# A change to a kernel

A Trainium2 kernel in raw Bass. Each change is traced through the code before it is run; then its result is given, and at the end why.

## The inputs

From the reference program:

~~~python
kernel_name = 'mk_prb_d1_jaxref_r8_3da866'
~~~

The reference program's inputs, by name, type and shape:

~~~text
L0_attn_x: float32 [16, 256, 128]
L0_attn_in_proj_w: float32 [4, 384, 128]
L0_attn_in_proj_b: float32 [4, 384]
L0_attn_out_proj_w: float32 [4, 128, 128]
L0_attn_out_proj_b: float32 [4, 128]
L0_attn_ffn1_w: float32 [4, 512, 128]
L0_attn_ffn1_b: float32 [4, 512]
L0_attn_ffn2_w: float32 [4, 128, 512]
L0_attn_ffn2_b: float32 [4, 128]
L0_attn_ln1_w: float32 [4, 128]
L0_attn_ln1_b: float32 [4, 128]
L0_attn_ln2_w: float32 [4, 128]
L0_attn_ln2_b: float32 [4, 128]
L0_attn_final_w: float32 [128]
L0_attn_final_b: float32 [128]
L0_ffn_router_prob: float32 [4, 256, 4]
L0_ffn_norm_w: float32 [128]
L0_ffn_norm_b: float32 [128]
L0_ffn_q_w: float32 [128, 128]
L0_ffn_q_b: float32 [128]
L0_ffn_k_w: float32 [128, 128]
L0_ffn_k_b: float32 [128]
L0_ffn_v_w: float32 [128, 128]
L0_ffn_v_b: float32 [128]
L0_ffn_o_w: float32 [128, 128]
L0_ffn_o_b: float32 [128]
~~~

## The kernel

This version passes the check below. Parts that the changes do not touch are left out, as marked.

~~~python
from contextlib import ExitStack
import numpy as np
import concourse.bass as bass
from concourse import mybir
F32 = mybir.dt.float32
F32R = mybir.dt.float32r
BF16 = mybir.dt.bfloat16
ALU = mybir.AluOpType
ACT = mybir.ActivationFunctionType
AX = mybir.AxisListType
P = 128
BATCH, T, D = 16, 256, 128
NT = T // P
LAYERS, FF = 4, 512
NF = FF // P
EPS = 1e-5
GROUPS = 4
CH = D // GROUPS
COPIES = 3
PARTS = ((0, 0, 1), (0, 1, 0))
ALIBI_ROW = 96
MAX_ROW = 127
MASKED = -1e30
QUARTER = BATCH // 4
OT_BANK = 2
A_Q, A_K, A_V, A_BV, A_BQ, A_BK, A_LNW, A_LNB, A_COLS = 0, 128, 256, 384, 512, 513, 514, 515, 516
C_O, C_BO, C_W1, C_W2, C_B2, C_LNW, C_LNB, C_B1, C_COLS = 0, 128, 256, 768, 1280, 1408, 1409, 1410, 1414
CF_COLS = 256
class Plan:
    def __init__(self, name, heads, causal, feed_forward, rounds):
        self.name, self.heads, self.causal, self.feed_forward, self.rounds = name, heads, causal, feed_forward, rounds
        self.dh = D // heads
        self.hg = heads // GROUPS
        self.scale = float(np.float32((self.dh if causal else D) ** -0.5))
        self.max_chunks = NT * self.hg // 2
        self.exp_chunks = 3 if causal else 2
        self.slot = 16 if causal else 32
        self.stack_dmas = self.hg + 1
        self.units = 2 * rounds
    def slot_steps(self, s, last_layer):
        def at(names, unit):
            return [(name, unit) for name in names.split()]
# ... lines 43 to 50 left out
        after = [
            at("v v+", s + 1) + at("xt", s + 2),
            at("xt+", s + 2) + at("op", s - 1),
            at("op+", s - 1) + at("qk", s + 2),
            [("pv", s, 0)] + at("qk+", s + 2),
            at("end", s - 2) if last_layer else [],
            at("xn2", s - 1) if ff else [],
# ... lines 58 to 60 left out
            at("negt negt+", s + 1) + [("pv", s, 2)]]
        for k in range(2, 3 * GROUPS):
            g, ch = divmod(k, 3)
            if ch < self.exp_chunks:
# ... lines 65 to 68 left out
        out += at("f1 f1+", s - 1) if ff else []
        out += [("pv", s, GROUPS - 1)] + at("pv+", s) + at("stack+", s + 2)
        return out + (at("store", s - 2) if last_layer else [])
    def steps(self, n, last_layer=False):
        for step, off, *g in self.slot_steps(0, last_layer) + self.slot_steps(1, last_layer):
            u = 2 * n + off
            if not isinstance(n, int) or 0 <= u < self.units:
                yield step, u, off % 2, n + off // 2, g, off
EXPERT = Plan("F", 8, False, False, BATCH // 2)
FIRST_END = (LAYERS - 1) * BATCH // 2 + 1
ENCODER = Plan("L", 16, True, True, LAYERS * BATCH // 2)
class Semaphores:
    def __init__(self, sem, name):
        self.a_stats = sem(f"{name}_a_stats")
        self.a_mv = sem(f"{name}_a_mv")
        self.a_eps = sem(f"{name}_a_eps")
        self.a_rstd = sem(f"{name}_a_rstd")
        self.a_xn = sem(f"{name}_a_xn")
        self.a_xt = sem(f"{name}_a_xt")
        self.a_xnt = sem(f"{name}_a_xnt")
        self.a_mask = sem(f"{name}_a_mask")
        self.a_qk = sem(f"{name}_a_qk")
        self.a_v = sem(f"{name}_a_v")
        self.a_y = sem(f"{name}_a_y")
        self.a_hi = sem(f"{name}_a_hi")
        self.a_lo = sem(f"{name}_a_lo")
        self.a_vst = sem(f"{name}_a_vst")
        self.b_max = sem(f"{name}_b_max")
        self.b_red = sem(f"{name}_b_red")
        self.b_nt = sem(f"{name}_b_nt")
        self.b_negt = sem(f"{name}_b_negt")
        self.b_s = sem(f"{name}_b_s")
        self.b_exp = sem(f"{name}_b_exp")
        self.b_pv = sem(f"{name}_b_pv")
        self.c_ost = sem(f"{name}_c_ost")
        self.c_ot = sem(f"{name}_c_ot")
        self.c_rec = sem(f"{name}_c_rec")
        self.c_attn = sem(f"{name}_c_attn")
        self.c_at = sem(f"{name}_c_at")
# ... lines 108 to 123 left out
        self.c_done = sem(f"{name}_c_done")
        self.wa = sem(f"{name}_wa")
        self.wc = sem(f"{name}_wc")
        self.wa_ok = sem(f"{name}_wa_ok")
        self.wc_ok = sem(f"{name}_wc_ok")
        self.parts = [sem(f"{name}_parts{s}") for s in range(2)]
        self.lo_parts = [sem(f"{name}_lo_parts{s}") for s in range(2)]
        self.stk = [sem(f"{name}_stk{s}") for s in range(2)]
        self.nmax = [sem(f"{name}_nmax{s}") for s in range(2)]
def wait_past(eng, sem, value):
    if isinstance(value, int) and value <= 0:
        return
    eng.wait_ge(sem, value)
def settle(eng, passed):
    eng.sem_inc(passed, 1)
def rounds_of(eng, plan, body):
    body(-1)
    body(0)
    body(1)
    with eng.Fori(2, plan.rounds - 1) as n:
        body(n)
    body(plan.rounds - 1)
    body(plan.rounds)
def encoder_rounds(eng, body):
    body(-1)
    body(0)
    body(1)
    with eng.Fori(2, FIRST_END) as n:
        body(n)
    with eng.Fori(FIRST_END, ENCODER.rounds - 1) as n:
        body(n, last_layer=True)
    body(ENCODER.rounds - 1, last_layer=True)
    body(ENCODER.rounds, last_layer=True)
def build(nc, x_in, wa_l, wc_l, wa_f, wc_f, fin_w, rows_q, rows_k, rows_kf, seg_in, seg_out, out):
    with ExitStack() as ctx:
        def sb(name, shape, dt=F32):
            return ctx.enter_context(nc.sbuf_tensor(name, shape, dt))
        def ps(name, shape):
            return ctx.enter_context(nc.psum_tensor(name, shape, F32))
        def sem(name):
            return ctx.enter_context(nc.semaphore(name))
        state = sb("state", [P, BATCH, NT, D])
        rest = sb("rest", [P, BATCH, NT, D])
        wa = {"F": sb("wa_f", [P, A_COLS]), "L": sb("wa_l", [P, A_COLS])}
        wc = {"F": sb("wc_f", [P, CF_COLS]), "L": sb("wc_l", [P, C_COLS])}
        fin = sb("fin", [P, 2, D])
        seg_rows = sb("seg_rows", [P, T])
        seg_cols = sb("seg_cols", [P, NT, D])
        qbd = {"L": sb("qbd_l", [P, 2, ENCODER.heads, T], F32R), "F": sb("qbd_f", [P, 2, EXPERT.heads, T], F32R)}
        kst = {"L": sb("kst_l", [P, 2, GROUPS, T], F32R), "F": sb("kst_f", [P, 2, GROUPS, T], F32R)}
        probs = sb("probs", [P, GROUPS, 3, 512])
        vst = {"L": sb("vst_l", [P, 2, NT, 2, 8, 32]), "F": sb("vst_f", [P, 2, NT, 1, 8, 32])}
        stats = sb("stats", [P, 3, 2, NT, 6])
        mv = sb("mv", [P, 3, 2, NT, 2])
        veps = sb("veps", [P, 3, 2, NT])
        rstd = sb("rstd", [P, 3, 2, NT])
        stats_all = sb("stats_all", [P, BATCH * NT, 6])
        mv_all = sb("mv_all", [P, BATCH * NT, 2])
        veps_all = sb("veps_all", [P, BATCH * NT])
        rstd_all = sb("rstd_all", [P, BATCH * NT])
        half = sb("half", [P, BATCH * NT])
        xn = sb("xn", [P, 2, 2, NT, D])
        xnt = sb("xnt", [P, 2, 2, T])
        y = sb("y", [P, 2, 2 * T])
        hi = sb("hi", [P, 2, 2 * T], F32R)
        lo = sb("lo", [P, 2, 2 * T], F32R)
        negm = sb("negm", [P, 2, NT, 16])
        negt = sb("negt", [16, 2, NT, P], F32R)
        ost = sb("ost", [P, 2, 2, T])
        rec = sb("rec", [P, 2, 32])
        attn = sb("attn", [P, 2, NT, D])
        attnt = sb("attnt", [P, 2, T])
        xb = sb("xb", [P, 2, NT, D])
        xb2 = sb("xb2", [P, 2, NT, D])
        tmp = sb("tmp", [P, 2, NT, D])
        hid = sb("hid", [P, 2, NF, T])
        fo = sb("fo", [P, 2, NT, D])
        ident = sb("ident", [P, P])
        identb = sb("identb", [P, P], BF16)
# ... lines 203 to 206 left out
        split = {p.name: nc.dram_tensor(f"split_{p.name}", [2, 2, p.hg, COPIES, p.dh, GROUPS * T], F32,
                                        kind="Internal").ap() for p in (EXPERT, ENCODER)}
        dense = [ps("dense0", [P, 512]), ps("dense1", [P, 512])]
        mxp = ps("mxp", [P, 3, 512])
        exp_ps = ps("exp_ps", [P, 2, 512])
# ... lines 212 to 232 left out
        s_store = [sem(f"s_store{s}") for s in range(2)]
        passed_dve, passed_pool, passed_sp = sem("passed_dve"), sem("passed_pool"), sem("passed_sp")
        S = {p.name: Semaphores(sem, p.name) for p in (EXPERT, ENCODER)}
        in_rows = probs[ALIBI_ROW:P, :, :, :].rearrange("p a b c -> p (a b c)")
        k_row, q_row = GROUPS * T, ENCODER.heads * T
        constant = [in_rows[:, 0:k_row], in_rows[:, k_row:2 * k_row], in_rows[:, 2 * k_row:2 * k_row + q_row]]
        block = ctx.enter_context(nc.Block())
        @block.sync
        def _(sp):
            xv = x_in.rearrange("b (t p) d -> p b t d", p=P)
            for k in range(4):
                sp.dma_start(rest[:, 4 * k:4 * k + 4, :, :], xv[:, 4 * k:4 * k + 4, :, :]).then_inc(s_x[k], 16)
            for dst, src in ((wa["F"], wa_f), (wc["F"], wc_f), (fin, fin_w), (seg_rows, seg_in), (seg_cols, seg_out)):
                sp.dma_start(dst[:], src).then_inc(s_w, 16)
            for dst, src in zip(constant, (rows_kf, rows_k, rows_q)):
                sp.dma_start(dst, src).then_inc(s_rows, 16)
            def keep_parts(plan, q, u, r, s):
                wait_past(sp, q.stk[s], 16 * plan.stack_dmas * r)
                settle(sp, passed_sp)
                sp.wait_ge(q.a_hi, u + 1)
                for qk in range(2):
                    for copy in range(COPIES):
                        if PARTS[qk][copy] == 0:
                            dst = split[plan.name][s, qk, :, copy].rearrange("i d (g t) -> i (d g) t", t=T)
                            sp.dma_start(dst, hi[:, s, qk * T:(qk + 1) * T].bitcast(F32)).then_inc(q.parts[s], 16)
            def stack_queries_and_keys(plan, q, u, r, s):
                sc = split[plan.name][s]
                sp.wait_ge(q.parts[s], 16 * 4 * (r + 1))
                settle(sp, passed_sp)
                sp.wait_ge(q.lo_parts[s], 16 * 2 * (r + 1))
                settle(sp, passed_sp)
                wait_past(sp, q.b_s, plan.exp_chunks * GROUPS * (u - 1))
                settle(sp, passed_sp)
                rows = COPIES * plan.dh
                sp.dma_start(kst[plan.name][0:plan.hg * rows, s, :, :].bitcast(F32),
                             sc[1].rearrange("i c d (g t) -> (i c d) g t", t=T)).then_inc(q.stk[s], 16)
                qd = qbd[plan.name][:, s].bitcast(F32).rearrange("p (g i) t -> p g i t", g=GROUPS)
                for i in range(plan.hg):
                    sp.dma_start(qd[i * rows:(i + 1) * rows, :, i, :],
                                 sc[0, i].rearrange("c d (g t) -> (c d) g t", t=T)).then_inc(q.stk[s], 16)
            def share(plan, q, step, u, s, r):
                if step == "qk+":
                    keep_parts(plan, q, u, r, s)
                elif step == "stack+":
                    stack_queries_and_keys(plan, q, u, r, s)
                elif step == "negt+":
                    sp.wait_ge(q.b_negt, u + 1)
                    sp.dma_start(qbd[plan.name][MAX_ROW:MAX_ROW + 1, s, :, :].bitcast(F32),
                                 negt[0:plan.heads, s, :, :].bitcast(F32)).then_inc(q.nmax[s], 16)
            def expert_round(n):
                for step, u, s, r, *_ in EXPERT.steps(n):
                    share(EXPERT, S["F"], step, u, s, r)
            rounds_of(sp, EXPERT, expert_round)
            q, per = S["L"], BATCH // 2
            sp.dma_start(wa["L"][:], wa_l[0]).then_inc(q.wa, 16)
            sp.wait_ge(S["F"].c_done, BATCH)
            sp.wait_ge(q.wa, 16)
            def load_a(layer):
                sp.wait_ge(q.a_vst, BATCH * layer)
                settle(sp, passed_sp)
                sp.dma_start(wa["L"][:], wa_l[layer]).then_inc(q.wa, 16)
                sp.wait_ge(q.wa, 16 * (layer + 1))
                settle(sp, passed_sp)
            def load_c(layer):
                sp.wait_ge(q.c_done, BATCH * (layer + 1))
                settle(sp, passed_sp)
                sp.dma_start(wc["L"][:], wc_l[layer]).then_inc(q.wc, 16)
                sp.wait_ge(q.wc, 16 * (layer + 1))
                settle(sp, passed_sp)
# ... lines 302 to 318 left out
            def layer_rounds(layer, last=False):
                with sp.Fori(1, per - 1) as j:
                    encoder_round(per * layer + j, last_layer=last)
                encoder_round(per * layer + per - 1, last_of=None if last else layer, last_layer=last)
# ... lines 323 to 337 left out
        def _(pool):
# ... lines 339 to 353 left out
            def inverse_deviation_of_quarter(k, count):
                rows_ = slice(k * QUARTER * NT, (k + 1) * QUARTER * NT)
                pool.wait_ge(s_mv, count)
                pool.tensor_scalar(veps_all[:, rows_], mv_all[:, rows_, 1], EPS, None, ALU.add).then_inc(s_eps, 1)
                pool.wait_ge(s_eps, count)
                pool.tensor_tensor(rstd_all[:, rows_], veps_all[:, rows_], half[:, rows_], ALU.pow).then_inc(s_rstd, 1)
            def inverse_deviation(q, stage, u, s):
                k = "AC".index(stage)
                ready, eps, done = (q.a_mv, q.a_eps, q.a_rstd) if stage == "A" else (q.c_mv, q.c_eps, q.c_rstd)
                pool.wait_ge(ready, u + 1)
                settle(pool, passed_pool)
                pool.tensor_scalar(veps[:, k, s, :], mv[:, k, s, :, 1], EPS, None, ALU.add).then_inc(eps, 1)
                pool.wait_ge(eps, u + 1)
                pool.tensor_tensor(rstd[:, k, s, :], veps[:, k, s, :], half[:, 0:NT], ALU.pow).then_inc(done, 1)
            def steps(plan, n, last_layer=False):
                q = S[plan.name]
                for step, u, s, r, g, _ in plan.steps(n, last_layer):
                    if step == "ln":
                        inverse_deviation(q, "A", u, s)
                    elif step == "end":
                        b = u - (LAYERS - 1) * BATCH
                        pool.wait_ge(s_end_mv, b + 1)
                        settle(pool, passed_pool)
                        pool.tensor_scalar(veps[:, 2, s, :], mv[:, 2, s, :, 1], EPS, None, ALU.add).then_inc(s_end_eps, 1)
                        pool.wait_ge(s_end_eps, b + 1)
                        settle(pool, passed_pool)
                        pool.tensor_tensor(rstd[:, 2, s, :], veps[:, 2, s, :], half[:, 0:NT], ALU.pow)\
                            .then_inc(s_end_rstd, 1)
                        bias = fin[:, 1, :].unsqueeze(1).to_broadcast([P, NT, D])
                        pool.tensor_tensor(rest[:, b, :, :], rest[:, b, :, :], bias, ALU.add).then_inc(s_end_rest, 1)
                    elif step == "end+":
                        b = u - (LAYERS - 1) * BATCH
                        weight = fin[:, 0, :].unsqueeze(1).to_broadcast([P, NT, D])
                        pool.wait_ge(s_end_norm, b + 1)
                        settle(pool, passed_pool)
                        pool.tensor_tensor(tmp[:, s, :, :], tmp[:, s, :, :], weight, ALU.mult).then_inc(s_end_scaled, 1)
                        pool.wait_ge(s_end_scaled, b + 1)
                        pool.wait_ge(s_end_rest, b + 1)
                        pool.wait_ge(s_store[s], 16 * (b // 2 + 1))
                        settle(pool, passed_pool)
                        pool.tensor_tensor(fo[:, s, :, :], tmp[:, s, :, :], rest[:, b, :, :], ALU.add).then_inc(s_final, 1)
                    elif step == "qk+":
                        pool.wait_ge(q.a_hi, u + 1)
                        wait_past(pool, q.lo_parts[s], 16 * 2 * r)
                        pool.tensor_tensor(lo[:, s, :], y[:, s, :], hi[:, s, :].bitcast(F32), ALU.subtract)\
                            .then_inc(q.a_lo, 1)
                        wait_past(pool, q.stk[s], 16 * plan.stack_dmas * r)
                        pool.wait_ge(q.a_lo, u + 1)
                        settle(pool, passed_pool)
                        for qk in range(2):
                            dst = split[plan.name][s, qk, :, PARTS[qk].index(1)].rearrange("i d (g t) -> i (d g) t", t=T)
                            pool.dma_start(dst, lo[:, s, qk * T:(qk + 1) * T].bitcast(F32)).then_inc(q.lo_parts[s], 16)
                    elif step == "op":
                        if plan.causal:
                            bt = u % BATCH
                            pool.wait_ge(q.c_done, u + 1)
                            pool.wait_ge(q.wc_ok, u + 1)
                            wait_past(pool, q.c_add, u - 1)
                            settle(pool, passed_pool)
                            for t in range(NT):
                                last = pool.tensor_tensor(xb[:, s, t, :], state[:, bt, t, :], wc["L"][:, C_BO:C_BO + D], ALU.add)
                            last.then_inc(q.c_xb, 1)
                        else:
                            pool.wait_ge(s_norm, u + 1)
                            wait_past(pool, q.c_done, u - 1)
                            settle(pool, passed_pool)
                            pool.tensor_tensor(xb[:, s, :, :], state[:, u, :, :], rest[:, u, :, :], ALU.add)\
                                .then_inc(q.c_xb, 1)
                    elif step == "op+" and plan.feed_forward:
                        inverse_deviation(q, "C", u, s)
                        wait_past(pool, q.c_done, BATCH + u - 1)
                        settle(pool, passed_pool)
                        for t in range(NT):
                            last = pool.tensor_tensor(xb2[:, s, t, :], state[:, u % BATCH, t, :], wc["L"][:, C_B2:C_B2 + D], ALU.add)
                        last.then_inc(q.c_xb2, 1)
            pool.memset(qbd["F"][:].bitcast(F32), 0.0).then_inc(s_zero, 1)
# ... lines 430 to 445 left out
        def _(dve):
            dve.memset(qbd["L"][0:ALIBI_ROW, :, :, :].bitcast(F32), 0.0).then_inc(s_initv, 1)
            def statistics_of_quarter(source, k, count):
                rows_ = range(k * QUARTER * NT, (k + 1) * QUARTER * NT)
                for r in rows_:
                    last = dve.bn_stats(stats_all[:, r, :], source[:, r // NT, r % NT, :])
                last.then_inc(s_stats, 1)
                dve.wait_ge(s_stats, count)
                settle(dve, passed_dve)
                for r in rows_:
                    last = dve.bn_aggr(mv_all[:, r, :], stats_all[:, r, :])
                last.then_inc(s_mv, 1)
            def first_norm(k):
                dve.wait_ge(s_rstd, k + 1)
                for b in range(k * QUARTER, (k + 1) * QUARTER):
                    for t in range(NT):
                        r = b * NT + t
                        last = dve.tensor_scalar(state[:, b, t, :], rest[:, b, t, :], mv_all[:, r, 0:1],
                                                 rstd_all[:, r:r + 1], ALU.subtract, ALU.mult)
                    last.then_inc(s_norm, 1)
            for k in range(4):
                dve.wait_ge(s_x[k], 16)
                settle(dve, passed_dve)
                statistics_of_quarter(rest, k, k + 1)
                if k:
# ... lines 471 to 473 left out
            def statistics(q, stage, u, s, source):
                k = "AC".index(stage)
                done, ready = (q.a_stats, q.a_mv) if stage == "A" else (q.c_stats, q.c_mv)
                settle(dve, passed_dve)
                for t in range(NT):
                    last = dve.bn_stats(stats[:, k, s, t, :], source[:, t, :])
                last.then_inc(done, 1)
                dve.wait_ge(done, u + 1)
                settle(dve, passed_dve)
                for t in range(NT):
                    last = dve.bn_aggr(mv[:, k, s, t, :], stats[:, k, s, t, :])
                last.then_inc(ready, 1)
            def normalise(q, stage, u, s, source):
                k = "AC".index(stage)
                rstd_ready, used, done = (q.a_rstd, q.a_xt, q.a_xn) if stage == "A" else (q.c_rstd, q.c_xt2, q.c_xn2)
                dve.wait_ge(rstd_ready, u + 1)
                wait_past(dve, used, u - 1)
                for t in range(NT):
                    last = dve.tensor_scalar(xn[:, k, s, t, :], source[:, t, :], mv[:, k, s, t, 0:1],
                                             rstd[:, k, s, t:t + 1], ALU.subtract, ALU.mult)
                last.then_inc(done, 1)
            def high_parts(q, u, r, s):
                dve.wait_ge(q.a_y, 2 * (u + 1))
                wait_past(dve, q.parts[s], 16 * 4 * r)
                dve.tensor_copy(hi[:, s, :], y[:, s, :]).then_inc(q.a_hi, 1)
            def place_values(plan, q, u, s):
                dve.wait_ge(q.a_v, u + 1)
                wait_past(dve, q.b_pv, GROUPS * (u - 1))
                bias = wa[plan.name][:, A_BV:A_BV + D]
                halves = 2 if plan.causal else 1
                for h in range(halves):
                    width = D // halves
                    for t in range(NT):
                        i0 = dense[0][:, t * D + h * width:t * D + (h + 1) * width].rearrange("p (h d) -> p h d", d=plan.dh)
                        i1 = bias[:, h * width:(h + 1) * width].rearrange("p (h d) -> p h d", d=plan.dh)
                        o = vst[plan.name][:, s, t, h, :, plan.slot * h:plan.slot * h + plan.dh]
                        last = dve.tensor_tensor(o, i0, i1, ALU.add)
                last.then_inc(q.a_vst, 1)
            def maxima(plan, q, u, s, g, ch):
                c = plan.max_chunks * (GROUPS * u + g) + ch
                qt, pair = ch % NT, ch // NT
                dve.wait_ge(q.b_max, c + 1)
                if g == 0 and ch == 0:
                    wait_past(dve, q.b_nt, u - 1)
                keys = P if plan.causal and qt == 0 else T
                h0 = plan.hg * g + 2 * pair
                dve.tensor_reduce(negm[:, s, qt, h0:h0 + 2],
                                  mxp[:, (plan.max_chunks * g + ch) % 3, :].rearrange("p (h t) -> p h t", h=2)[:, :, 0:keys],
                                  AX.X, ALU.max, negate=True).then_inc(q.b_red, 1)
            def divide_by_sums(plan, q, u, s):
                slots = P // plan.slot * 4
                v = mxp[:, OT_BANK, :].rearrange("p (a c) -> p a c", c=plan.slot)
                dve.wait_ge(q.c_ot, u + 1)
                dve.reciprocal(rec[:, s, 0:slots], v[:, :, plan.dh]).then_inc(q.c_rec, 1)
                dve.wait_ge(q.c_rec, u + 1)
                wait_past(dve, q.c_at, u - 1)
                r = rec[:, s, 0:slots].unsqueeze(2).to_broadcast([P, slots, plan.dh])
                o = attn[:, s, :, :].rearrange("p t (a d) -> p (t a) d", d=plan.dh)
                dve.tensor_tensor(o, v[:, :, 0:plan.dh], r, ALU.mult).then_inc(q.c_attn, 1)
            def steps(plan, n, last_layer=False):
                q = S[plan.name]
                for step, u, s, r, g, _ in plan.steps(n, last_layer):
                    bt = u % BATCH if plan.causal else u
                    if step == "ln":
                        if plan.causal:
                            dve.wait_ge(q.c_done, u + 1)
                        else:
                            dve.wait_ge(s_norm, u + 1)
                        statistics(q, "A", u, s, state[:, bt])
                    elif step == "xn":
                        normalise(q, "A", u, s, state[:, bt])
                    elif step == "xt+" and not plan.causal:
                        dve.wait_ge(q.a_xnt, u + 1)
                        dve.tensor_tensor(xnt[:, 0, s, :], xnt[:, 0, s, :], seg_rows[:], ALU.mult).then_inc(q.a_mask, 1)
                    elif step == "qk+":
                        high_parts(q, u, r, s)
                    elif step == "v+":
                        place_values(plan, q, u, s)
                    elif step == "max":
                        maxima(plan, q, u, s, *g)
                    elif step == "negt+":
                        dve.wait_ge(q.b_nt, u + 1)
                        wait_past(dve, q.nmax[s], 16 * r)
                        dve.tensor_copy(negt[0:plan.heads, s, :, :],
                                        dense[1][0:plan.heads, 0:T].rearrange("p (t c) -> p t c", t=NT))\
                           .then_inc(q.b_negt, 1)
                    elif step == "pv+":
                        dve.wait_ge(q.b_pv, GROUPS * (u + 1))
                        wait_past(dve, q.c_ot, u - 1)
                        dve.tensor_copy(ost[:, s, :, :].rearrange("p r t -> p (r t)"), pvp[:, :]).then_inc(q.c_ost, 1)
                    elif step == "ot+":
                        divide_by_sums(plan, q, u, s)
                    elif step == "at+" and not plan.causal:
                        dve.wait_ge(q.c_at, u + 1)
                        wait_past(dve, q.c_op, u - 1)
                        dve.tensor_tensor(attnt[:, s, :], dense[1][:, 0:T], seg_rows[:], ALU.mult).then_inc(q.c_attnt, 1)
                    elif step == "op+":
                        projected = dense[0][:, 0:T].rearrange("p (t d) -> p t d", t=NT)
                        dve.wait_ge(q.c_op, u + 1)
                        if plan.feed_forward:
                            dve.wait_ge(q.c_xb, u + 1)
                            dve.tensor_tensor(state[:, bt, :, :], projected, xb[:, s, :, :], ALU.add).then_inc(q.c_add, 1)
                            dve.wait_ge(q.c_add, u + 1)
                            statistics(q, "C", u, s, state[:, bt])
                        else:
                            bias = wc["F"][:, C_BO:C_BO + D].unsqueeze(1).to_broadcast([P, NT, D])
                            dve.tensor_tensor(tmp[:, s, :, :], projected, bias, ALU.add).then_inc(q.c_add, 1)
                            dve.wait_ge(q.c_add, u + 1)
                            dve.tensor_tensor(tmp[:, s, :, :], tmp[:, s, :, :], seg_cols[:], ALU.mult).then_inc(q.c_add2, 1)
                            dve.wait_ge(q.c_add2, u + 1)
                            dve.wait_ge(q.c_xb, u + 1)
                            dve.tensor_tensor(rest[:, bt, :, :], tmp[:, s, :, :], xb[:, s, :, :], ALU.add).then_inc(q.c_done, 1)
                    elif step == "end":
                        b = u - (LAYERS - 1) * BATCH
                        dve.wait_ge(q.c_done, BATCH + u + 1)
                        settle(dve, passed_dve)
                        for t in range(NT):
                            last = dve.bn_stats(stats[:, 2, s, t, :], state[:, b, t, :])
# ... lines 592 to 597 left out
                    elif step == "end+":
# ... lines 599 to 601 left out
                        for t in range(NT):
                            last = dve.tensor_scalar(tmp[:, s, t, :], state[:, b, t, :], mv[:, 2, s, t, 0:1],
                                                     rstd[:, 2, s, t:t + 1], ALU.subtract, ALU.mult)
                        last.then_inc(s_end_norm, 1)
                    elif step == "xn2":
                        normalise(q, "C", u, s, state[:, bt])
                    elif step == "f2+":
                        dve.wait_ge(q.c_f2, u + 1)
                        dve.wait_ge(q.c_xb2, u + 1)
                        dve.tensor_tensor(state[:, bt, :, :], dense[0][:, 0:T].rearrange("p (t d) -> p t d", t=NT),
                                          xb2[:, s, :, :], ALU.add).then_inc(q.c_done, 1)
            rounds_of(dve, EXPERT, lambda n: steps(EXPERT, n))
            dve.wait_ge(S["F"].c_done, BATCH)
# ... lines 615 to 617 left out
        def _(act):
            act.wait_ge(s_rows, 16 * 3)
            for s in range(2):
                for stack, source in zip((kst["F"], kst["L"], qbd["L"]), constant):
                    act.activation(stack[ALIBI_ROW:P, s, :, :].rearrange("p h t -> p (h t)"), source, ACT.Copy)                       .then_inc(s_rounded, 1)
            act.wait_ge(s_w, 16 * 5)
            def steps(plan, n):
                q = S[plan.name]
                for step, u, s, r, g, _ in plan.steps(n):
                    if step == "xt+":
                        w = wa[plan.name]
                        act.wait_ge(q.a_xt, u + 1)
                        wait_past(act, q.a_v, u - 1)
                        act.activation(xnt[:, 0, s, :], dense[1][:, 0:T], ACT.Identity, bias=w[:, A_LNB:A_LNB + 1],
                                       scale=w[:, A_LNW:A_LNW + 1]).then_inc(q.a_xnt, 1)
                    elif step == "qk+":
                        w = wa[plan.name]
                        act.wait_ge(q.a_qk, u + 1)
                        wait_past(act, q.a_lo, u - 1)
                        for k, col in enumerate((A_BQ, A_BK)):
                            act.activation(y[:, s, k * T:(k + 1) * T], dense[1][:, k * T:(k + 1) * T], ACT.Identity,
                                           bias=w[:, col:col + 1]).then_inc(q.a_y, 1)
                    elif step == "exp":
                        G, ch = GROUPS * u + g[0], g[1]
                        if ch == 0:
                            wait_past(act, q.b_pv, G - GROUPS + 1)
                        act.wait_ge(q.b_s, plan.exp_chunks * G + ch + 1)
                        act.activation(probs[:, g[0], ch, :], exp_ps[:, (plan.exp_chunks * g[0] + ch) % 2, :], ACT.Exp,
                                       scale=plan.scale).then_inc(q.b_exp, 1)
                    elif step == "at+" and plan.causal:
                        act.wait_ge(q.c_at, u + 1)
                        wait_past(act, q.c_op, u - 1)
                        act.activation(attnt[:, s, :], dense[1][:, 0:T], ACT.Copy).then_inc(q.c_attnt, 1)
                    elif step == "xt2+":
                        w = wc["L"]
                        act.wait_ge(q.c_xt2, u + 1)
                        wait_past(act, q.c_f1, 2 * (u - 1))
                        act.activation(xnt[:, 1, s, :], dense[0][:, 0:T], ACT.Identity, bias=w[:, C_LNB:C_LNB + 1],
                                       scale=w[:, C_LNW:C_LNW + 1]).then_inc(q.c_xn2t, 1)
                    elif step == "f1+":
                        wait_past(act, q.c_f2, u - 1)
                        for f in range(NF):
                            if f % 2 == 0:
                                act.wait_ge(q.c_f1, 2 * u + f // 2 + 1)
                            act.activation(hid[:, s, f, :], dense[f // 2][:, (f % 2) * T:(f % 2 + 1) * T], ACT.Gelu,
                                           bias=wc["L"][:, C_B1 + f:C_B1 + f + 1]).then_inc(q.c_gelu, 1)
            rounds_of(act, EXPERT, lambda n: steps(EXPERT, n))
            act.wait_ge(S["F"].c_done, BATCH)
            rounds_of(act, ENCODER, lambda n: steps(ENCODER, n))
        @block.tensor
        def _(pe):
            def transposes(out_bank, sources, done):
                for k, src in enumerate(sources):
                    width = src.shape[0]
                    last = pe.transpose(out_bank[0:src.shape[1], k * width:(k + 1) * width], src, ident[:, :])
                last.then_inc(done, 1)
            def steps(plan, n, read):
                q = S[plan.name]
                def dense_job(bank, sem, count, unit_offset):
                    if read[bank] is not None:
                        before, per_round, constant = read[bank]
                        pe.wait_ge(before, per_round * n + constant)
                    read[bank] = (sem, 2 * count, count * (unit_offset + 1))
                for step, u, s, r, g, off in plan.steps(n):
                    if step == "xt":
                        if plan.causal:
                            pe.wait_ge(q.wa_ok, n + 2)
                        pe.wait_ge(q.a_xn, u + 1)
                        dense_job(1, q.a_xnt, 1, off)
                        transposes(dense[1], [xn[:, 0, s, t, :] for t in range(NT)], q.a_xt)
                    elif step == "qk":
                        w = wa[plan.name]
                        pe.wait_ge(q.a_xnt if plan.causal else q.a_mask, u + 1)
                        dense_job(1, q.a_y, 2, off)
                        for k, col in enumerate((A_Q, A_K)):
                            last = pe.matmul(dense[1][:, k * T:(k + 1) * T], w[:, col:col + D], xnt[:, 0, s, :],
                                             start=True, stop=True)
                        last.then_inc(q.a_qk, 1)
                    elif step == "v":
                        w = wa[plan.name]
                        dense_job(0, q.a_vst, 1, off)
                        for t in range(NT):
                            last = pe.matmul(dense[0][:, t * D:(t + 1) * D], xnt[:, 0, s, t * P:(t + 1) * P],
                                             w[:, A_V:A_V + D], start=True, stop=True)
                        last.then_inc(q.a_v, 1)
                    elif step == "max":
                        ch = g[1]
                        if g == [0, 0]:
                            pe.wait_ge(q.stk[s], 16 * plan.stack_dmas * (r + 1))
                        k_unit = plan.max_chunks * g[0] + ch
                        bank = k_unit % 3
                        if k_unit >= 3:
                            pe.wait_ge(q.b_red, plan.max_chunks * GROUPS * u + k_unit - 2)
                        if k_unit == OT_BANK:
                            wait_past(pe, q.c_attn, u - 1)
                        qt, pair = ch % NT, ch // NT
                        for k in range(2):
                            h = plan.hg * g[0] + 2 * pair + k
                            last = pe.matmul(mxp[:, bank, k * T:(k + 1) * T],
                                             qbd[plan.name][0:MAX_ROW, s, h, qt * P:(qt + 1) * P],
# ... lines 718 to 724 left out
                    elif step == "negt":
                        pe.wait_ge(q.b_red, GROUPS * plan.max_chunks * (u + 1))
                        dense_job(1, q.b_negt, 1, off)
                        transposes(dense[1], [negm[:, s, t, 0:plan.heads] for t in range(NT)], q.b_nt)
                    elif step == "exp":
                        ch, h0 = g[1], plan.hg * g[0]
                        if g == [0, 0]:
                            pe.wait_ge(q.nmax[s], 16 * (r + 1))
                        bank = (plan.exp_chunks * g[0] + ch) % 2
                        wait_past(pe, q.b_exp, plan.exp_chunks * (GROUPS * u + g[0]) + ch - 1)
                        if not plan.causal:
                            kt, rhs = ch, qbd["F"][:, s, h0:h0 + 2, :]
# ... lines 737 to 748 left out
                    elif step == "pv":
                        G = GROUPS * u + g[0]
# ... lines 751 to 811 left out
            def run(plan):
                read = [None, None]
                def body(n):
                    steps(plan, n, read)
                    for k in range(2):
                        if read[k] is not None:
                            before, per_round, constant = read[k]
                            read[k] = (before, per_round, constant - per_round)
                rounds_of(pe, plan, body)
# ... lines 821 to 827 left out
def constant_rows():
    slopes = (2.0 ** -(2.0 ** -(np.log2(ENCODER.heads) - 3))) ** np.arange(1, ENCODER.heads + 1)
    slopes = slopes.astype(np.float32)
    bias = (slopes[:, None] * np.arange(T, dtype=np.float32)[None] / np.float32(ENCODER.scale)).astype(np.float32)
    high = (bias.view(np.uint32) & np.uint32(0xFFFFF000)).view(np.float32)
    low = bias - high
    n = P - ALIBI_ROW
    rq = np.zeros((n, GROUPS, ENCODER.hg, T), np.float32)
    rk = np.zeros((n, GROUPS, T), np.float32)
    for i in range(ENCODER.hg):
        for part, b in enumerate((high, low)):
            rq[2 * i + part, :, i, :] = 1.0
            rk[2 * i + part] = b[i::ENCODER.hg]
    rk[n - 1] = 1.0
    rkf = np.zeros((n, GROUPS, T), np.float32)
    rkf[n - 1] = 1.0
    return rq.reshape(n, -1), rk.reshape(n, -1), rkf.reshape(n, -1)
def segments():
    experts = 4
    keep = np.arange(D)[:, None] < (D // 2 ** (np.arange(T) // (T // experts)))[None]
    keep = keep.astype(np.float32)
    return keep, np.ascontiguousarray(keep.T.reshape(NT, P, D).transpose(1, 0, 2))
def kernel(**inputs):
    import concourse.bacc as bacc
    from concourse.bass_utils import run_bass_kernel_spmd
    g = {k: np.asarray(v) for k, v in inputs.items()}
    def rows(v):
        return np.broadcast_to(v[None], (P, v.shape[0]))
    head = np.arange(D).reshape(2, 2, 4, ENCODER.dh)
    v_order = head.transpose(1, 0, 2, 3).reshape(-1)
    o_order = head.transpose(0, 2, 1, 3).reshape(-1)
    def by_stack(plan):
        return np.arange(D).reshape(GROUPS, plan.hg, plan.dh).transpose(1, 2, 0).reshape(-1)
    order, order_f = by_stack(ENCODER), by_stack(EXPERT)
    wa, wc = [], []
    for l in range(LAYERS):
        w, b = g["L0_attn_in_proj_w"][l], g["L0_attn_in_proj_b"][l]
        wa.append(np.concatenate([
            w[0:D][order].T, w[D:2 * D][order].T, w[2 * D:][v_order].T, rows(b[2 * D:][v_order]),
            b[0:D][order][:, None], b[D:2 * D][order][:, None], g["L0_attn_ln1_w"][l][:, None], g["L0_attn_ln1_b"][l][:, None]], 1))
        w2 = g["L0_attn_ffn2_w"][l].T.reshape(NF, P, D).transpose(1, 0, 2).reshape(P, -1)
        wc.append(np.concatenate([
            g["L0_attn_out_proj_w"][l].T[o_order], rows(g["L0_attn_out_proj_b"][l]), g["L0_attn_ffn1_w"][l].T, w2,
            rows(g["L0_attn_ffn2_b"][l]), g["L0_attn_ln2_w"][l][:, None], g["L0_attn_ln2_b"][l][:, None],
            g["L0_attn_ffn1_b"][l].reshape(NF, P).T], 1))
    wa_f = np.concatenate([
        g["L0_ffn_q_w"][order_f].T, g["L0_ffn_k_w"][order_f].T, g["L0_ffn_v_w"].T, rows(g["L0_ffn_v_b"]),
        g["L0_ffn_q_b"][order_f][:, None], g["L0_ffn_k_b"][order_f][:, None], g["L0_ffn_norm_w"][:, None], g["L0_ffn_norm_b"][:, None]], 1)
    wc_f = np.concatenate([g["L0_ffn_o_w"].T, rows(g["L0_ffn_o_b"])], 1)
    fin = np.stack([rows(g["L0_attn_final_w"]), rows(g["L0_attn_final_b"])], 1)
    rq, rk, rkf = constant_rows()
    seg_in, seg_out = segments()
    named = {
        "x": g["L0_attn_x"], "wa_l": np.stack(wa), "wc_l": np.stack(wc), "wa_f": wa_f, "wc_f": wc_f, "fin": fin,
        "rows_q": rq, "rows_k": rk, "rows_kf": rkf, "seg_in": seg_in, "seg_out": seg_out}
    nc = bacc.Bacc("TRN2", target_bir_lowering=False, num_devices=1)
    arrays, args = {}, []
    for name, a in named.items():
        a = np.ascontiguousarray(a)
        arrays[f"in_{name}"] = a
        args.append(nc.dram_tensor(f"in_{name}", a.shape, mybir.dt.from_np(a.dtype), kind="ExternalInput").ap())
    result = nc.dram_tensor("out_0", (BATCH, T, D), F32, kind="ExternalOutput").ap()
    build(nc, *args, result)
    r = run_bass_kernel_spmd(nc, [arrays], core_ids=[0])
    return r.results[0]["out_0"]
~~~

## The check

Each version is built for the chip and then run in the instruction-level simulator with its race detector on. The run must end, and the outputs must be finite and agree with the reference within bounds. A version can fail by a data race, a semaphore race, a deadlock, NaN or inf, wrong values, a read of memory that it has not written, or a refusal by the build. The simulator fills memory that was never written with NaN and refuses most reads of bytes that still belong to an earlier tile.

## Change 1, to the kernel above

~~~diff
--- before.py
+++ after.py
@@ -89,7 +89,6 @@
         self.a_mask = sem(f"{name}_a_mask")
         self.a_qk = sem(f"{name}_a_qk")
         self.a_v = sem(f"{name}_a_v")
-        self.a_y = sem(f"{name}_a_y")
         self.a_hi = sem(f"{name}_a_hi")
         self.a_lo = sem(f"{name}_a_lo")
         self.a_vst = sem(f"{name}_a_vst")
@@ -184,7 +183,6 @@
         half = sb("half", [P, BATCH * NT])
         xn = sb("xn", [P, 2, 2, NT, D])
         xnt = sb("xnt", [P, 2, 2, T])
-        y = sb("y", [P, 2, 2 * T])
         hi = sb("hi", [P, 2, 2 * T], F32R)
         lo = sb("lo", [P, 2, 2 * T], F32R)
         negm = sb("negm", [P, 2, NT, 16])
@@ -249,8 +247,8 @@
             def keep_parts(plan, q, u, r, s):
                 wait_past(sp, q.stk[s], 16 * plan.stack_dmas * r)
                 settle(sp, passed_sp)
-                sp.wait_ge(q.a_hi, u + 1)
                 for qk in range(2):
+                    sp.wait_ge(q.a_hi, 2 * u + qk + 1)
                     for copy in range(COPIES):
                         if PARTS[qk][copy] == 0:
                             dst = split[plan.name][s, qk, :, copy].rearrange("i d (g t) -> i (d g) t", t=T)
@@ -393,14 +391,11 @@
                         settle(pool, passed_pool)
                         pool.tensor_tensor(fo[:, s, :, :], tmp[:, s, :, :], rest[:, b, :, :], ALU.add).then_inc(s_final, 1)
                     elif step == "qk+":
-                        pool.wait_ge(q.a_hi, u + 1)
-                        wait_past(pool, q.lo_parts[s], 16 * 2 * r)
-                        pool.tensor_tensor(lo[:, s, :], y[:, s, :], hi[:, s, :].bitcast(F32), ALU.subtract)\
-                            .then_inc(q.a_lo, 1)
                         wait_past(pool, q.stk[s], 16 * plan.stack_dmas * r)
-                        pool.wait_ge(q.a_lo, u + 1)
                         settle(pool, passed_pool)
                         for qk in range(2):
+                            pool.wait_ge(q.a_lo, 2 * u + qk + 1)
+                            settle(pool, passed_pool)
                             dst = split[plan.name][s, qk, :, PARTS[qk].index(1)].rearrange("i d (g t) -> i (d g) t", t=T)
                             pool.dma_start(dst, lo[:, s, qk * T:(qk + 1) * T].bitcast(F32)).then_inc(q.lo_parts[s], 16)
                     elif step == "op":
@@ -492,10 +487,14 @@
                     last = dve.tensor_scalar(xn[:, k, s, t, :], source[:, t, :], mv[:, k, s, t, 0:1],
                                              rstd[:, k, s, t:t + 1], ALU.subtract, ALU.mult)
                 last.then_inc(done, 1)
-            def high_parts(q, u, r, s):
-                dve.wait_ge(q.a_y, 2 * (u + 1))
-                wait_past(dve, q.parts[s], 16 * 4 * r)
-                dve.tensor_copy(hi[:, s, :], y[:, s, :]).then_inc(q.a_hi, 1)
+            def low_parts(plan, q, u, r, s):
+                wait_past(dve, q.lo_parts[s], 16 * 2 * r)
+                settle(dve, passed_dve)
+                for qk, col in enumerate((A_BQ, A_BK)):
+                    dve.wait_ge(q.a_hi, 2 * u + qk + 1)
+                    part = slice(qk * T, (qk + 1) * T)
+                    dve.scalar_tensor_tensor(lo[:, s, part], dense[1][:, part], wa[plan.name][:, col:col + 1],
+                                             hi[:, s, part].bitcast(F32), ALU.add, ALU.subtract).then_inc(q.a_lo, 1)
             def place_values(plan, q, u, s):
                 dve.wait_ge(q.a_v, u + 1)
                 wait_past(dve, q.b_pv, GROUPS * (u - 1))
@@ -546,7 +545,7 @@
                         dve.wait_ge(q.a_xnt, u + 1)
                         dve.tensor_tensor(xnt[:, 0, s, :], xnt[:, 0, s, :], seg_rows[:], ALU.mult).then_inc(q.a_mask, 1)
                     elif step == "qk+":
-                        high_parts(q, u, r, s)
+                        low_parts(plan, q, u, r, s)
                     elif step == "v+":
                         place_values(plan, q, u, s)
                     elif step == "max":
@@ -633,10 +632,11 @@
                     elif step == "qk+":
                         w = wa[plan.name]
                         act.wait_ge(q.a_qk, u + 1)
-                        wait_past(act, q.a_lo, u - 1)
+                        wait_past(act, q.a_lo, 2 * (u - 1))
+                        wait_past(act, q.parts[s], 16 * 4 * r)
                         for k, col in enumerate((A_BQ, A_BK)):
-                            act.activation(y[:, s, k * T:(k + 1) * T], dense[1][:, k * T:(k + 1) * T], ACT.Identity,
-                                           bias=w[:, col:col + 1]).then_inc(q.a_y, 1)
+                            act.activation(hi[:, s, k * T:(k + 1) * T], dense[1][:, k * T:(k + 1) * T], ACT.Identity,
+                                           bias=w[:, col:col + 1]).then_inc(q.a_hi, 1)
                     elif step == "exp":
                         G, ch = GROUPS * u + g[0], g[1]
                         if ch == 0:
@@ -688,7 +688,7 @@
                     elif step == "qk":
                         w = wa[plan.name]
                         pe.wait_ge(q.a_xnt if plan.causal else q.a_mask, u + 1)
-                        dense_job(1, q.a_y, 2, off)
+                        dense_job(1, q.a_lo, 2, off)
                         for k, col in enumerate((A_Q, A_K)):
                             last = pe.matmul(dense[1][:, k * T:(k + 1) * T], w[:, col:col + D], xnt[:, 0, s, :],
                                              start=True, stop=True)
~~~

### Trace

1. The hunks in order.
 - `Semaphores`: `a_y` goes.
 - Buffers: `y` ([P, 2, 512] fp32) goes, so SBUF shrinks.
 - SP `keep_parts`: the one wait `a_hi >= u + 1` becomes `a_hi >= 2 * u + qk + 1` per half.
 - Pool "qk+": the subtraction into `lo` and its waits go. The two DMAs now wait `a_lo >= 2 * u + qk + 1`.
 - DVE: `high_parts` becomes `low_parts`, a `scalar_tensor_tensor` per half from `dense[1]`, `wa` and `hi` into `lo`.
 - DVE "qk+": the call changes.
 - ACT "qk+": it writes `hi` in place of `y`, increments `a_hi` per half, and gains a wait on `parts[s]`.
 - PE "qk": `dense[1]` is released by `a_lo`, two per unit, in place of `a_y`.

2. Removed names. Printed uses of `a_y` were ACT's increment, DVE's wait and PE's `dense_job`, and all three change. Printed uses of `y` were ACT, DVE and Pool, and all three change. Lines 751 to 811 and other parts are left out. What is printed leaves no dangling name.

3. SP counts. For u=0 the waits are `a_hi >= 1` and 2. For u=1 they are 3 and 4. For u=17 they are 35 and 36. ACT increments `a_hi` twice per unit, half 0 first, so value 2u+1 means columns 0:256 of `hi[:, s]` are written and 2u+2 means 256:512. The DMA for `qk` reads exactly `qk * T:(qk + 1) * T`. Counts and slices agree.

4. Is `hi` overwritten while SP's DMAs still read it? Each unit issues four hi DMAs on `parts[s]`: `(0, 0, 1)` has two zeros and `(0, 1, 0)` has two, so 64. ACT waits `parts[s] >= 16 * 4 * r`. At u=2, s=0, r=1 it needs 64, which is unit 0 in full; at u=16, r=8, it needs 512. Full sums are the counts that the Trainium skill's page "DMA: Bandwidth & Descriptors" requires. The next increments on that semaphore come from DMAs behind `a_hi` values that ACT posts after this wait, so they cannot satisfy it early.

5. DVE also reads `hi`. ACT waits `a_lo >= 2 * (u - 1)`. At u=2 this is 2, both halves of unit 0, the previous user of slot 0. At u=3 it is 4, units 0 and 1. The read is closed by `wait_past(act, q.a_lo, 2 * (u - 1))`.

6. Is `lo` overwritten under Pool's DMAs? Pool issues two per unit, 32 on `lo_parts[s]`. DVE waits `16 * 2 * r`: none at r=0, 32 at r=1, 224 at r=7. Pool's next DMAs on that slot need `a_lo` posted after DVE's wait. That closes both the memory and the semaphore question. The DMAs read half `qk` after `a_lo >= 2 * u + qk + 1`, so half 1 is not read before it is written.

7. `split` reuse. Pool still waits `stk[s]` at `16 * plan.stack_dmas * r` before both DMAs, followed by `settle`. SP keeps the same wait. The removed Pool wait on `a_hi` guarded only the `hi` operand of the removed subtraction.

8. Can the new waits cycle? For u=2, ACT needs unit 0's hi DMAs. Those need unit 0's `a_hi` and, at r=0, no `stk`. For u=4, slot 0, ACT needs unit 2's DMAs, which need unit 0's stack DMAs; these in turn need unit 0's parts and low parts. Each of these edges between units goes to an older unit. Within one unit the order is PE `a_qk`, ACT `a_hi`, DVE `a_lo`, then Pool, SP and PE's next bank job. No edge runs back.

9. PE release. `dense_job(1, q.a_lo, 2, off)` stores `(a_lo, 4, 2 * (off + 1))`. With u = 2n + off the next job waits 4n + 2·off + 2 = 2(u+1); after a round the constant falls by 4. The second `a_lo` follows DVE's wait on `a_hi >= 2u + 2`, so ACT's reads are finished too. PE cannot overwrite either half early.

10. Operands of the new instruction. Input 0 is PSUM; the pointer scalar and input 1 are SBUF, all from partition 0. The page "PSUM — Partial Sum Buffer" allows one PSUM tensor input on VectorE, and there is exactly one. The output `lo` is SBUF. The fp32 value of `dense + bias` minus `hi` matches the old `y - hi`, and ACT converts on its write to F32R as it already does for `kst`. Values look right.

11. Is `wa` replaced while DVE reads `A_BQ` or `A_BK`? `load_a(layer)` waits `a_vst >= 16 * layer`. On DVE `low_parts(u)` runs in slot u-2 and `place_values(u)` in slot u-1, so the final `a_vst` of a layer follows its bias reads on the same queue. First reads follow `wa_ok` on PE, then `a_qk`, then `a_hi`. For "F", ACT waits `s_w` at 80 before any `a_hi`. Both directions are closed.

12. Do ACT and DVE use PSUM at the same time? ACT posts `a_hi = 2u + 1` after half 0 and goes straight on to `dense[1][:, 256:512]`, with no wait between the two activations. DVE passes `dve.wait_ge(q.a_hi, 2 * u + qk + 1)` at qk=0 with value 2u+1 and reads `dense[1][:, 0:256]`. `dense[1]` is `ps("dense1", [P, 512])` in fp32: 512 × 4 = 2048 bytes, one bank on all four quadrants.

13. Does disjointness of columns save this? The page "PSUM — Partial Sum Buffer" says no: two engines on one bank and quadrant at once collide, ScalarE reading beside VectorE reading included, even at disjoint columns, and readers can get wrong data. For u=0, `a_hi=1` releases DVE while ACT's second activation, 256 columns long, is running or about to start. Nothing orders that second activation with DVE's half 0. DVE's half 1 waits `a_hi >= 2` and is safe. The same overlap recurs for every unit of both plans.

14. Was this bank protected before? ACT alone read the q/k result from `dense[1]`; DVE and Pool read `y` in SBUF. The SBUF copy kept the second engine off the bank, and it is gone.

15. Weighing. Counts, slot reuse, `wa` lifetime, operand legality and wait cycles all close. One open fault remains: the unordered ACT and DVE reads of bank `dense[1]`, possible from unit 0 on. Two reads change no bytes, so a detector that follows only read-write pairs would let the version through; a bank check would stop it. The forecast is a PSUM bank conflict, with real doubt over read-read detection.

Verdict before the run: it fails with a data race (chance of passing: 42 in 100).

### Result

The version failed with a data race.

~~~text
PsumBankConflict: PSUM bank conflict (core 0): DVE READ(dense1) and the earlier Activation READ(dense1) both use PSUM bank 1, partitions 0-31, and nothing orders them: the earlier instruction is Activation instruction #9 and engine DVE is only synchronized with Activation instructions through #8.
Prior Instruction I-3867 : ACT Activation out=[dt.float32r@hi_set+256:[[1024, 128], [1, 256]]] in=[dt.float32@dense1_set+256:[[512, 128], [1, 256]], dt.float32@wa_f_set+513:[[516, 128], [1, 1]], 1, 0] func=ActivationFunctionType.Identity  update:S[F_a_hi]++1
Current Instruction I-1887 : DVE TensorScalarPtr wait:S[F_a_hi]>=1 out=[dt.float32r@lo_set:[[1024, 128], [1, 256]]] in=[dt.float32@dense1_set:[[512, 128], [1, 256]], dt.float32@wa_f_set+512:[[516, 128], [1, 1]], dt.float32@hi_set:[[1024, 128], [1, 256]]] op0=AluOpType.add reverse0=False op1=AluOpType.subtract reverse1=False apply_transpose=False is_tensor_scalar_addr=False is_scalar_tensor_tensor=True is_tensor_tensor_scan=False negate_second_output=False  update:S[F_a_lo]++1
~~~

## Trying a fix

Steps 12 and 13 found this fault: Activation I-3867 reads `dense1_set+256`, while DVE I-1887, released at `F_a_hi>=1`, reads `dense1_set`, both in bank 1. DVE must wait for both activations, count `2 * (u + 1)`, before its first half; SP's per-half waits touch only SBUF and can stay.

~~~diff
--- before.py
+++ after.py
@@ -491,6 +491,6 @@
                 wait_past(dve, q.lo_parts[s], 16 * 2 * r)
                 settle(dve, passed_dve)
+                dve.wait_ge(q.a_hi, 2 * (u + 1))
                 for qk, col in enumerate((A_BQ, A_BK)):
-                    dve.wait_ge(q.a_hi, 2 * u + qk + 1)
                     part = slice(qk * T, (qk + 1) * T)
                     dve.scalar_tensor_tensor(lo[:, s, part], dense[1][:, part], wa[plan.name][:, col:col + 1],
~~~

ACT posts two counts per unit, so `2 * (u + 1)` is reached only after its second read of `dense[1]`; both DVE instructions follow. PE still waits for both `a_lo` counts before reusing the bank. ACT's second activation needs nothing from DVE's half 0 of that unit, so the later wait adds no cycle, and no buffer changes. The remaining risk is a fault hidden behind the early stop, in left-out code or in the new `lo` path. Chance of passing: 88 in 100.

The patched version passed the check.

The run confirms that waiting for both activations clears the bank conflict; the patched version was not run on a chip. The patch cures the fault and gives up DVE's half 0 beside ACT's half 1. Another place, untried, is a wait for `a_lo >= 2 * u + 1` before ACT's second activation, so the cause's "must wait for both activations" is too strong. The cause's "touch only SBUF" is false: SP's DMAs also write `split`, a DRAM tensor; none touches PSUM.

## Why change 1 failed

The deciding rule, in the message and on the Trainium skill's PSUM page, goes by bank and quadrant: two engines' reads conflict even at disjoint columns. The page measured such pairs raising `PSUM_COLLISION`, mostly with wrong data for the readers. A run on a chip could therefore raise that error and get wrong data if the two overlap (not run).

The trace in hindsight. Steps 12 and 13 decided it.

Step 7 is false in "guarded only the `hi` operand of the removed subtraction": Pool had no other wait for `y`, and its `a_hi` wait covered `y` too, since DVE passed `a_y >= 2 * (u + 1)` before raising `a_hi`. The conclusion is unharmed, as that subtraction is gone.

The result settles step 15's doubt: the simulator does flag two reads of one bank. The patched version passed, so no second fault showed behind the first, and step 2's omitted lines hid no use of a removed name that stopped the build.

To carry over. When a second engine comes to access a PSUM bank, reads included, check that each of its accesses is ordered, before or after, with every access of the first engine to the same bank and quadrant. Half-by-half semaphore counts over disjoint columns of one bank do not by themselves give that order.
